# A change to a kernel

A Trainium2 kernel in Tile for eight cores. Each change is traced through the code before it is run; then its result is given, and at the end why.

## The reference

~~~python
import numpy as np
import jax
import jax.numpy as jnp
def _softmax(x, axis=-1):
    return jax.nn.softmax(x, axis=axis)
def _gelu(x):
    return jax.nn.gelu(x, approximate=True)
def _silu(x):
    return jax.nn.silu(x)
def _sigmoid(x):
    return jax.nn.sigmoid(x)
def _layernorm(x, axis=-1, eps=1e-05):
    m = jnp.mean(x, axis=axis, keepdims=True)
    v = jnp.var(x, axis=axis, keepdims=True)
    return (x - m) / jnp.sqrt(v + eps)
def _scatter_add(tgt, idx, src, axis=0):
    return tgt.at[idx].add(src)
def _segment_sum(src, seg, n):
    return jax.ops.segment_sum(src, seg, n)
kernel_name = 'mk_adaln_ffn_d1_seqx_r4_ec64cc'
def setup_float32(seed: int=0):
    np.random.seed(seed)
    _w = jnp.asarray
    def _rec_inputs():
        import jax
        import jax.numpy as jnp
        _rk = jax.random.key(0)
        x = -0.000125 + 0.9999 * jax.random.normal(jax.random.fold_in(_rk, 1), (64, 64, 1024), jnp.float32)
        _lenS = 64 - jax.random.randint(jax.random.fold_in(_rk, 7), (64,), 0, max(1, 64 // 4) + 1, jnp.int32)
        _lenS2 = 64 - jax.random.randint(jax.random.fold_in(_rk, 8), (64,), 0, max(1, 64 // 4) + 1, jnp.int32)
        cond_128 = 0.0061147 + 1.02565 * jax.random.normal(jax.random.fold_in(_rk, 11), (64, 128), jnp.float32)
        fside_S_0 = -0.022604 + 0.987366 * jax.random.normal(jax.random.fold_in(_rk, 12), (64,), jnp.float32)
        return (x, cond_128, fside_S_0)
    x, cond_128, fside_S_0 = _rec_inputs()
    def _L0_cond_setup():
        import jax, jax.numpy as jnp
        import numpy as np
        from jax import lax
        N, C_IN, L = (32, 64, 1024)
        C_OUT, K, GROUPS = (64, 9, 4)
        C_DIM, PAD, STRIDE = (128, 4, 1)
        key = jax.random.key(0)
        k1, k2, k3, k4, k5 = jax.random.split(key, 5)
        x = jax.random.normal(k1, (N, C_IN, L), dtype=jnp.float32)
        c = jax.random.normal(k2, (N, C_DIM), dtype=jnp.float32)
        weight = jax.random.normal(k3, (C_OUT, C_IN // GROUPS, K), dtype=jnp.float32)
        c_weight = jax.random.normal(k4, (C_OUT, C_DIM), dtype=jnp.float32)
        bias = jax.random.normal(k5, (C_OUT,), dtype=jnp.float32)
        return {'x': x, 'c': c, 'weight': weight, 'c_weight': c_weight, 'bias': bias}
    _L0_cond_all = _L0_cond_setup()
    _L0_cond_in = {k: v for k, v in _L0_cond_all.items() if k in ('weight', 'c_weight')}
    del _L0_cond_all
    def _L0_ffn_setup():
        import jax, jax.numpy as jnp
        import numpy as np
        B, S, D = (4, 512, 1024)
        NUM_EXPERTS, TOP_K = (3, 2)
        def _expert_outputs(h, w1, b1, w2, b2):
            pre = jnp.einsum('bsd,edf->ebsf', h, w1) + b1[:, None, None, :]
            act = jnp.stack([jnp.tanh(pre[0]), jax.nn.gelu(pre[1], approximate=False), jax.nn.silu(pre[2])])
            return jnp.einsum('ebsf,efd->ebsd', act, w2) + b2[:, None, None, :]
        key = jax.random.key(0)
        ks = jax.random.split(key, 8)
        scale_in = 1.0 / np.sqrt(D)
        scale_gate = 1.0 / np.sqrt(D + 1)
        return {'h': jax.random.normal(ks[0], (B, S, D), dtype=jnp.float32), 'gate_w': jax.random.uniform(ks[1], (D + 1, NUM_EXPERTS), minval=-scale_gate, maxval=scale_gate, dtype=jnp.float32), 'gate_b': jnp.zeros((NUM_EXPERTS,), dtype=jnp.float32), 'w1': jax.random.uniform(ks[2], (NUM_EXPERTS, D, D), minval=-scale_in, maxval=scale_in, dtype=jnp.float32), 'b1': jnp.zeros((NUM_EXPERTS, D), dtype=jnp.float32), 'w2': jax.random.uniform(ks[3], (NUM_EXPERTS, D, D), minval=-scale_in, maxval=scale_in, dtype=jnp.float32), 'b2': jnp.zeros((NUM_EXPERTS, D), dtype=jnp.float32)}
    _L0_ffn_all = _L0_ffn_setup()
    _L0_ffn_in = {k: v for k, v in _L0_ffn_all.items() if k in ('gate_w', 'gate_b', 'w1', 'b1', 'w2', 'b2')}
    del _L0_ffn_all
    return {'x': x, 'cond_128': cond_128, 'fside_S_0': fside_S_0, 'L0_cond_weight': _L0_cond_in['weight'], 'L0_cond_c_weight': _L0_cond_in['c_weight'], 'L0_ffn_gate_w': _L0_ffn_in['gate_w'], 'L0_ffn_gate_b': _L0_ffn_in['gate_b'], 'L0_ffn_w1': _L0_ffn_in['w1'], 'L0_ffn_b1': _L0_ffn_in['b1'], 'L0_ffn_w2': _L0_ffn_in['w2'], 'L0_ffn_b2': _L0_ffn_in['b2']}
def reference_float32(x, cond_128, fside_S_0, L0_cond_weight, L0_cond_c_weight, L0_ffn_gate_w, L0_ffn_gate_b, L0_ffn_w1, L0_ffn_b1, L0_ffn_w2, L0_ffn_b2):
    import jax
    import jax.numpy as jnp
    def _L0_cond_ref(x, c, weight, c_weight, bias):
        import jax, jax.numpy as jnp
        import numpy as np
        from jax import lax
        N, C_IN, L = (32, 64, 1024)
        C_OUT, K, GROUPS = (64, 9, 4)
        C_DIM, PAD, STRIDE = (128, 4, 1)
        out = lax.conv_general_dilated(x, weight, window_strides=(STRIDE,), padding=[(PAD, PAD)], dimension_numbers=('NCH', 'OIH', 'NCH'), feature_group_count=GROUPS)
        ctx = jnp.einsum('nd,od->no', c, c_weight)
        out = out + ctx[:, :, None] + bias[None, :, None]
        return out
    def _L0_ffn_ref(h, gate_w, gate_b, w1, b1, w2, b2):
        import jax, jax.numpy as jnp
        import numpy as np
        B, S, D = (4, 512, 1024)
        NUM_EXPERTS, TOP_K = (3, 2)
        def _expert_outputs(h, w1, b1, w2, b2):
            pre = jnp.einsum('bsd,edf->ebsf', h, w1) + b1[:, None, None, :]
            act = jnp.stack([jnp.tanh(pre[0]), jax.nn.gelu(pre[1], approximate=False), jax.nn.silu(pre[2])])
            return jnp.einsum('ebsf,efd->ebsd', act, w2) + b2[:, None, None, :]
        b, s, d = h.shape
        vision_len = int(s * 0.3)
        text_strength = jnp.mean(jnp.abs(h[:, vision_len:, :]), axis=(1, 2), keepdims=True)
        vision_strength = jnp.mean(jnp.abs(h[:, :vision_len, :]), axis=(1, 2), keepdims=True)
        modality_ratio = text_strength / (vision_strength + 1e-08)
        modality_ratio = jnp.broadcast_to(modality_ratio, (b, s, 1))
        router_input = jnp.concatenate([h, modality_ratio], axis=-1)
        gate_logits = router_input @ gate_w + gate_b
        gate_scores = jax.nn.softmax(gate_logits, axis=-1)
        top_val, top_idx = jax.lax.top_k(gate_scores, TOP_K)
        top_val = top_val / (jnp.sum(top_val, axis=-1, keepdims=True) + 1e-08)
        expert_out = _expert_outputs(h, w1, b1, w2, b2)
        moe_out = jnp.zeros_like(h)
        batch_idx = jnp.arange(b)
        for i in range(TOP_K):
            j = top_idx[:, 0, i]
            out_i = expert_out[j, batch_idx]
            moe_out = moe_out + top_val[..., i:i + 1] * out_i
        return moe_out
    x = x + _L0_ffn_ref(_L0_cond_ref(x, cond_128, L0_cond_weight, L0_cond_c_weight, fside_S_0), L0_ffn_gate_w, L0_ffn_gate_b, L0_ffn_w1, L0_ffn_b1, L0_ffn_w2, L0_ffn_b2)
    return x
_drawn_inputs = setup_float32
def setup_float32(seed=0):
    import zlib
    import numpy as np
    out = dict(_drawn_inputs(seed))
    spreads = {'L0_ffn_gate_b': (0.0, 0.504), 'L0_ffn_b1': (0.0, 0.798), 'L0_ffn_b2': (0.0, 0.1)}
    factors = {}
    for name, (base, spread) in spreads.items():
        noise = np.random.default_rng([zlib.crc32(name.encode()), seed]).standard_normal(out[name].shape)
        drawn = base * np.exp(spread * noise) if base else spread * noise
        out[name] = jnp.asarray(drawn.astype(out[name].dtype))
    for name, factor in factors.items():
        out[name] = (out[name] * factor).astype(out[name].dtype)
    return out
def setup_inputs():
    return {k: jnp.asarray(v).astype(jnp.bfloat16) for k, v in setup_float32(0).items()}
def reference(**inputs):
    out = reference_float32(**{k: v.astype(jnp.float32) for k, v in inputs.items()})
    return jax.tree.map(lambda v: v.astype(jnp.bfloat16), out)
~~~

## The kernel

This version passes the check below.

~~~python
import ml_dtypes
import numpy as np
from concourse import mybir, bass
from concourse.libnrt import TRN2_NUM_CORES_PER_NODE as NODE, PhysicalAddress, get_dma_mask_from_physical, logical_to_physical_core_id
from concourse.kernels.custom_comms.operand import DstId, remote_transfer
from concourse.kernels.custom_comms.mesh import tile_mesh_allgather_device
I32 = mybir.dt.int32
ET = mybir.EngineType
BF = mybir.dt.bfloat16
F32 = mybir.dt.float32
ALU = mybir.AluOpType
ACT = mybir.ActivationFunctionType
AX = mybir.AxisListType
def input_shard_spec():
    ax = ("core_a", "core_b", "hbm")
    return {"x": (ax, None, None), "cond_128": (ax, None)}
def consts():
    c = np.zeros((128, 200), np.float32)
    c[:, 0:128] = np.eye(128)
    c[:, 192:200] = 512 * np.arange(8)
    k = c[:, 128:192]
    g = np.arange(8) >= 2
    k[:8, 0:8] = np.arange(8) - np.array([6, 7] + [0] * 6)[:, None]
    k[:8, 8:16] = np.triu(np.ones((8, 8)), 1) * g[:, None] * g
    k[:8, 16:24] = g[:, None] == g
    k[:8, 36] = g
    k[:, 24:33] = [0, 0, 0, 2, 2, 2, 1, 1, 1]
    k[:8, 33] = np.arange(8)
    k[:, 34] = np.arange(128) % 64
    for r in range(4):
        k[32 * r + 8:32 * r + 11, 50:53] = np.eye(3)
    k[:, 38:46] = [2, 2, 4, 4, 6, 6, 8, 8]
    k[:, 46:50] = [1, 3, 5, 7]
    k[:, 56] = np.arange(128) // 16 % 2 == 0
    k[:, 57] = np.arange(128) // 16 % 2 == 1
    q = np.arange(128) % 32
    k[:, 58] = (q >= 4) & (q < 8)
    k[:, 59] = (q < 4) * 1.0 - k[:, 58]
    k[:, 60:64] = (q < 8)[:, None] & (q[:, None] % 4 == np.arange(4))
    return c.astype(ml_dtypes.bfloat16)
def cores(arm):
    lg = arm.logical % NODE
    ph = lambda q: logical_to_physical_core_id(q, arm.node_id_4, trn_type="TRN2")
    return lg % 8, ph(lg), lambda r: ph(lg - lg % 8 + r)
def kernel(tc, ins, outs):
    nc = tc.nc
    x, cond, cbias = ins["x"], ins["cond_128"], ins["fside_S_0"]
    cw, ccw = ins["L0_cond_weight"], ins["L0_cond_c_weight"]
    gw, gb = ins["L0_ffn_gate_w"], ins["L0_ffn_gate_b"]
    w1, b1, w2, b2 = ins["L0_ffn_w1"], ins["L0_ffn_b1"], ins["L0_ffn_w2"], ins["L0_ffn_b2"]
    out = outs[0]
    const_d = nc.inline_tensor(consts(), name="const_c")
    V = nc.vector
    OK = "the indices are computed in range"
    def load_regs(ap, eng, hi):
        return nc.values_load_multi_w_load_instructions(ap, engines=[eng], min_val=0, max_val=hi, skip_runtime_bounds_check_because=OK)[1]
    man = tc.manual_schedule(engines={ET.PE, ET.DVE, ET.Activation, ET.Pool})
    man.__enter__()
    man_sp = tc.manual_schedule(engines={ET.SP})
    man_sp.__enter__()
    with tc.sbuf_pool(name="cst", bufs=1) as cst, tc.sbuf_pool(name="wk", bufs=2) as wk:
        w1p_cm = tc.sbuf_pool(name="w1p", bufs=1)
        w1p = w1p_cm.__enter__()
        wn = cst.tile([64, 16, 9], BF, name="wn")
        nc.sync.dma_start(out=wn[:], in_=cw[:, :, :])
        cb = cst.tile([128, 200], BF, name="cb")
        nc.sync.dma_start(out=cb[:], in_=const_d[:])
        ident = cb[:, 0:128]
        xp = cst.tile([128, 4, 1040], BF, name="xp", tag="xp")
        warm = cst.tile([128, 512], BF, name="warm", tag="warm")
        V.memset(warm[:], 0.0)
        ones = cst.tile([128, 1], F32, name="ones")
        V.memset(ones[:], 1.0)
        b1r = cst.tile([128, 128], BF, name="b1r")
        V.memset(b1r[:], 0.0)
        V.memset(xp[:, :, 0:4], 0.0)
        V.memset(xp[:, :, 1028:1040], 0.0)
        hush = cst.tile([128, 2], F32, name="hush")
        nc.scalar.activation(hush[:, 0:1], ones[:], ACT.Exp)
        for p in range(4):
            nc.sync.dma_start(out=xp[:, p, 4:1028], in_=x[2 * p:2 * p + 2].rearrange("n c l -> (n c) l"))
        ccn = cst.tile([64, 128], BF, name="ccn", tag="ccn")
        nc.gpsimd.dma_start(out=ccn[:], in_=ccw[:, :])
        cn = cst.tile([8, 128], BF, name="cn", tag="cn")
        nc.gpsimd.dma_start(out=cn[:], in_=cond[:, :])
        biasb = cst.tile([1, 64], BF, name="biasb", tag="biasb")
        nc.gpsimd.dma_start(out=biasb[:], in_=cbias[:].unsqueeze(0))
        gwm = cst.tile([128, 8, 3], BF, name="gwm")
        nc.gpsimd.dma_start(out=gwm[:], in_=gw[0:1024, :].rearrange("(m s) e -> m s e", s=8))
        gwl = cst.tile([128, 3], BF, name="gwl")
        nc.gpsimd.dma_start(out=gwl[:], in_=gw[1024:1025, :].to_broadcast([128, 3]))
        gbb = cst.tile([128, 3], BF, name="gbb")
        nc.gpsimd.dma_start(out=gbb[:], in_=gb[:].unsqueeze(0).to_broadcast([128, 3]))
        nc.gpsimd.dma_start(out=b1r[0:12, :], in_=b1[:, 0:512].rearrange("e (j f) -> e j f", f=128))
        W1 = [w1p.tile([128, 3, 8, 512], BF, name=f"w1_{hf}") for hf in range(2)]
        def load_w1(hf, e):
            nc.sync.dma_start(out=W1[hf][:, e], in_=w1[e, :, 512 * hf:512 * hf + 512].rearrange("(m s) f -> m s f", s=8))
        for e in range(3):
            load_w1(0, e)
        b1b = cst.tile([128, 3, 1024], BF, name="b1b")
        nc.sync.dma_start(out=b1b[:], in_=b1[:, :].unsqueeze(0).to_broadcast([128, 3, 1024]))
        load_w1(1, 0)
        load_w1(1, 1)
        gwp = cst.tile([128, 8, 32], BF, name="gwp", tag="warm")
        nc.gpsimd.memset(gwp[:], 0.0)
        nc.gpsimd.tensor_copy(gwp[:, :, 8:11], gwm[:])
        hT = cst.tile([128, 8, 8, 64], BF, name="hT", tag="hT")
        h0lo = cst.tile([128, 8, 8], BF, name="h0lo")
        h0f = cst.tile([128, 8, 8], F32, name="h0f")
        A = cst.tile([128, 8, 2], F32, name="A")
        ctx = cst.tile([128, 64], BF, name="ctx")
        ones1 = cst.tile([1, 128], BF, name="ones1")
        cTr = cst.tile([128, 4, 32], BF, name="cTr")
        sel = cst.tile([128, 4, 128], BF, name="sel", tag="at00")
        wr = cst.tile([128, 9, 64], BF, name="wr")
        hs = cst.tile([128, 8, 6, 64], BF, name="hs")
        info = cst.tile([8, 1], F32, name="info")
        inft = cst.tile([128, 24], BF, name="inft")
        infb = inft[0:8, :]
        ir = cst.tile([1, 3, 8], I32, name="ir")
        ip = cst.tile([1, 4, 2], I32, name="ip")
        lgh = cst.tile([128, 2, 8, 64], BF, name="lgh", tag="at01")
        lgs = cst.tile([128, 2, 8, 64], BF, name="lgs")
        pa_cm, pb_cm = tc.psum_pool(name="pa", bufs=1), tc.psum_pool(name="pb", bufs=1, side="right")
        pa, pb = pa_cm.__enter__(), pb_cm.__enter__()
        if True:
            T = [(pa if i >= 2 else pb).tile([128, 2, 512], F32, name=f"T{i}") for i in range(4)]
            wa, wb = T[2], T[3]
            def heat(n):
                for _ in range(n):
                    nc.tensor.matmul(T[1][:, 1, :], warm[:, 0:128], warm[:], start=True, stop=True)
            wm = cst.tile([64, 9, 2, 16], BF, name="wm", tag="wm")
            ck = cst.tile([128, 64], F32, name="ck")
            V.tensor_copy(ck[:], cb[:, 128:192])
            for c in range(2):
                V.tensor_scalar(out=wm[:, :, c, :], in0=wn[:].rearrange("o i k -> o k i"), scalar1=ck[0:64, 56 + c:57 + c], scalar2=None, op0=ALU.mult)
            heat(7)
            V.memset(cTr[:], 0.0)
            V.memset(ones1[:], 1.0)
            B = cst.tile([8, 3], F32, name="B")
            M = cst.tile([8, 3], F32, name="M")
            H = cst.tile([8, 2, 4], F32, name="H")
            Lo = cst.tile([8, 3], F32, name="Lo")
            V.memset(B[:], 0.0)
            V.memset(M[:, 0:1], 4.0)
            V.memset(M[:, 2:3], 5.0)
            V.memset(H[:], 0.0)
            od = cst.tile([8, 2, 3, 8], F32, name="od")
            V.memset(od[:], 0.0)
            V.memset(Lo[:], 0.0)
            V.memset(inft[:], 0.0)
            V.tensor_copy(infb[:, 17:18], ck[0:8, 33:34])
            V.tensor_copy(inft[:, 20:23], ck[:, 50:53])
            V.tensor_copy(sel[:], cb[:, 188:192].unsqueeze(2).to_broadcast([128, 4, 128]))
            nc.tensor.matmul(wb[:, 1, 0:64], ccn[:], ident[0:64, 0:64], start=True, stop=True)
            nc.tensor.matmul(wb[:, 1, 64:72], cn[:], ident[0:8, 0:8], start=True, stop=True)
            for k in range(9):
                for r in range(4):
                    ps = T[2 + k // 5][32 * r:32 * r + 32, 0, 64 * (k % 5):64 * (k % 5) + 64]
                    nc.tensor.matmul(ps, wm[:, 8 - k].rearrange("o c i -> o (c i)"), ident[0:64, 0:64], start=True, stop=True, skip_group_check=True, tile_position=(0, 32 * r))
            heat(1)
            V.tensor_copy(wr[:, 0:5, :], wa[:, 0, 0:320].rearrange("p (k c) -> p k c", c=64))
            nc.scalar.copy(wr[:, 5:9, :], wb[:, 0, 0:256].rearrange("p (k c) -> p k c", c=64))
            cwT = cst.tile([128, 64], BF, name="cwT")
            chi = cst.tile([128, 64], BF, name="chi")
            clo = cst.tile([128, 64], F32, name="clo")
            nc.scalar.copy(cwT[:], wb[:, 1, 0:64])
            for h in range(2):
                nc.scalar.copy(cTr[:, h:4:2, 0:8].rearrange("m i (g p) -> m i g p", g=2), wb[:, 1, 64:72].rearrange("m (p i) -> m i p", i=2).unsqueeze(2).to_broadcast([128, 2, 2, 4]))
            nsel = cst.tile([128, 2, 128], BF, name="nsel", tag="wm")
            NM = cst.tile([128, 2, 6], F32, name="NM", tag="cn")
            NH = cst.tile([128, 2, 6], F32, name="NH")
            G = cst.tile([128, 2], F32, name="G")
            def context():
                cx = wa[:, 1, 0:64]
                nc.tensor.matmul(cx, cTr[:].rearrange("m r j -> m (r j)"), cwT[:], start=True, stop=False)
                nc.tensor.matmul(cx, ones1[:], biasb[:], start=False, stop=True)
                V.tensor_copy(chi[:], cx)
                V.tensor_scalar(out=clo[:], in0=cx, scalar1=ck[:, 58:59], scalar2=None, op0=ALU.mult)
                V.scalar_tensor_tensor(out=ctx[:], in0=chi[:], scalar=ck[:, 59:60], in1=clo[:], op0=ALU.mult, op1=ALU.add)
                V.tensor_copy(nsel[:], ident[:, 0:2].unsqueeze(2).to_broadcast([128, 2, 128]))
            for p in range(4):
                ps = T[2 * (p % 2):2 * (p % 2) + 2]
                for u in range(16):
                    if (p, u) == (0, 3):
                        context()
                    s0, s1 = max(0, u - 8), min(7, u)
                    for r in range(4):
                        nc.tensor.matmul(
                            ps[r // 2][:, r % 2, s0 * 32:(s1 + 1) * 32],
                            xp[32 * r:32 * r + 32, p, u:u + 1017:8],
                            wr[32 * r:32 * r + 32, 8 - u + s0:8 - u + s1 + 1, 32 * (r % 2):32 * (r % 2) + 32],
                            start=(u == 0), stop=False, skip_group_check=True)
                for r in range(4):
                    nc.tensor.matmul(ps[r // 2][:, r % 2, 0:256], sel[32 * r:32 * r + 32, p, :], ctx[32 * r:32 * r + 32, 32 * (r % 2):32 * (r % 2) + 32].unsqueeze(1).to_broadcast([32, 8, 32]), start=False, stop=True, skip_group_check=True)
                for n2 in range(2):
                    dst = hT[:, :, 2 * p + n2, :].rearrange("p s (h c) -> p h s c", h=2)
                    pv = ps[n2][:, :, 0:256].rearrange("p h (s c) -> p h s c", c=32)
                    if n2:
                        nc.scalar.copy(dst, pv)
                        nc.scalar.copy(h0f[:, 2 * p + 1, :], ps[1][:, 0, 0:256:32])
                        nc.scalar.copy(h0f[:, 2 * p, :], ps[0][:, 0, 0:256:32])
                    else:
                        V.tensor_copy(dst, pv)
                n = 2 * p
                junk = wk.tile([128, 8, 64], BF, name="junk", tag="t", bufs=3)
                for j, cs in enumerate((slice(0, 19), slice(19, 64))):
                    nc.scalar.activation(junk[:, :, cs], hT[:, :, n, cs], ACT.Abs, accum_out=A[:, n, j:j + 1])
                    V.tensor_reduce(out=A[:, n + 1, j:j + 1], in_=hT[:, :, n + 1, cs], op=ALU.add, axis=AX.XY, apply_absolute_value=True)
                nc.gpsimd.tensor_tensor(out=h0lo[:, n:n + 2, :], in0=h0f[:, n:n + 2, :], in1=hT[:, :, n:n + 2, 0].rearrange("p s n -> p n s"), op=ALU.subtract)
            g0, gs, RC, rows = T[2][0:8, 0, 256:259], T[2][0:8, 1, 256:258], T[3][0:8, 0, 256:262].rearrange("b (k e) -> b k e", k=2), T[3][0:1, 1, 256:280].rearrange("a (k b) -> a k b", k=3)
            zE = [T[0][:, 0, :], T[0][:, 1, :], T[1][:, 0, :]]
            logT = T[1][:, 1, :]
            todo = [(e, j, s) for e in range(3) for j in range(4) for s in range(8)]
            def fill(n):
                for _ in range(min(4 * n, len(todo))):
                    e, j, s = todo.pop(0)
                    f = slice(128 * j, 128 * j + 128)
                    nc.tensor.matmul(zE[e][:, f], W1[0][:, e, s, f], hT[:, s, 0:2, :].rearrange("m n c -> m (n c)"), start=(s == 0), stop=(s == 7), skip_group_check=True)
            fill(4)
            for s in range(8):
                nc.tensor.matmul(g0, hT[:, s, :, 0], gwm[:, s, :], start=(s == 0), stop=False, skip_group_check=True)
            for s in range(8):
                nc.tensor.matmul(g0, h0lo[:, :, s], gwm[:, s, :], start=False, stop=(s == 7), skip_group_check=True)
            for j in range(2):
                nc.tensor.matmul(gs[:, j:j + 1], A[:, :, j], ones[:], start=True, stop=True)
            for s in range(8):
                for g in (s % 4,):
                    nc.tensor.matmul(logT[32 * g:32 * g + 32, :], gwp[:, s, :], hT[:, s, :, :].rearrange("m n c -> m (n c)"), start=(s < 4), stop=(s >= 4), skip_group_check=True, tile_position=(0, 32 * g))
            fill(4)
            iota, tri, one8 = ck[0:8, 0:8], cb[0:8, 136:144], cb[0:8, 144:152]
            L = cst.tile([8, 3], F32, name="L")
            d = cst.tile([8, 8], F32, name="d")
            V.tensor_tensor(out=L[:], in0=g0, in1=gbb[0:8, :], op=ALU.add)
            V.tensor_scalar(out=d[:, 0:1], in0=gs[:, 0:1], scalar1=1.0 / (19 * 1024), scalar2=1e-8, op0=ALU.mult, op1=ALU.add)
            V.tensor_scalar(out=d[:, 1:2], in0=gs[:, 1:2], scalar1=1.0 / (45 * 1024), scalar2=None, op0=ALU.mult)
            V.tensor_scalar(out=L[:], in0=L[:], scalar1=d[:, 0:1], scalar2=None, op0=ALU.mult)
            V.reciprocal(d[:, 2:3], d[:, 0:1])
            V.scalar_tensor_tensor(out=L[:], in0=gwl[0:8, :], scalar=d[:, 1:2], in1=L[:], op0=ALU.mult, op1=ALU.add)
            V.tensor_tensor(out=info[:, 0:1], in0=d[:, 1:2], in1=d[:, 2:3], op=ALU.mult)
            Q = cst.tile([8, 3, 2], F32, name="Q")
            L0 = L[:, 0:1].to_broadcast([8, 2])
            V.tensor_tensor(out=Q[:, 0, :], in0=L0, in1=L[:, 1:3], op=ALU.is_ge)
            V.tensor_tensor(out=Q[:, 1:3, 0], in0=L0, in1=L[:, 1:3], op=ALU.is_lt)
            V.tensor_tensor(out=Q[:, 1, 1:2], in0=L[:, 1:2], in1=L[:, 2:3], op=ALU.is_ge)
            V.tensor_tensor(out=Q[:, 2, 1:2], in0=L[:, 1:2], in1=L[:, 2:3], op=ALU.is_lt)
            W = cst.tile([8, 3], F32, name="W")
            V.tensor_tensor(out=W[:], in0=Q[:, :, 0], in1=Q[:, :, 1], op=ALU.add)
            V.tensor_tensor(out=infb[:, 1:10].rearrange("b (k e) -> b k e", k=3), in0=W[:].unsqueeze(1).to_broadcast([8, 3, 3]),
                            in1=ck[0:8, 24:33].rearrange("b (k e) -> b k e", k=3), op=ALU.is_equal)
            X = infb[:, 1:4]
            nc.tensor.matmul(RC[:, 1, :], one8, X, start=True, stop=True)
            nc.tensor.matmul(RC[:, 0, :], tri, X, start=True, stop=True)
            b1t = T[2][:, 1, 288:300]
            b1c = cst.tile([128, 3, 4], F32, name="b1c", tag="biasb")
            fill(4)
            nc.tensor.matmul(b1t, b1r[:], ident[:, 0:12], start=True, stop=True)
            fill(4)
            logS = wk.tile([128, 512], F32, name="logS", tag="zb", bufs=4)
            nc.scalar.copy(logS[:], logT)
            nc.scalar.copy(b1c[:].rearrange("f e j -> f (e j)"), b1t)
            nc.scalar.copy(lgh[:, 0].rearrange("e n c -> e (n c)"), logS[:])
            nc.gpsimd.tensor_tensor(out=lgh[:, 1].rearrange("e n c -> e (n c)"), in0=logS[:], in1=lgh[:, 0].rearrange("e n c -> e (n c)"), op=ALU.subtract)
            V.tensor_copy(Lo[:, 1:2], X[:, 0:1])
            V.tensor_scalar(out=Lo[:, 0:1], in0=X[:, 0:1], scalar1=-1.0, scalar2=1.0, op0=ALU.mult, op1=ALU.add)
            lf = cst.tile([8, 3], F32, name="lf")
            lx = cst.tile([8, 3], F32, name="lx")
            t0 = cst.tile([8, 3], F32, name="t0")
            t1 = cst.tile([8, 3], F32, name="t1")
            V.tensor_tensor(out=od[:, 0], in0=RC[:, 1, :].unsqueeze(2).to_broadcast([8, 3, 8]), in1=ck[0:8, 38:46].unsqueeze(1).to_broadcast([8, 3, 8]), op=ALU.is_ge)
            V.tensor_tensor(out=od[:, 1, :, 0:4], in0=RC[:, 1, :].unsqueeze(2).to_broadcast([8, 3, 4]), in1=ck[0:8, 46:50].unsqueeze(1).to_broadcast([8, 3, 4]), op=ALU.is_equal)
            V.tensor_reduce(out=H[:, :, 1:4], in_=od[:], op=ALU.add, axis=AX.X)
            V.tensor_tensor(out=lf[:], in0=RC[:, 0, :], in1=H[:, 0, 1:4], op=ALU.is_equal)
            V.tensor_tensor(out=B[:, 1:3], in0=H[:, 0, 0:2], in1=H[:, 0, 1:3], op=ALU.add)
            V.tensor_scalar(out=M[:, 1:2], in0=H[:, 1, 1:2], scalar1=4.0, scalar2=None, op0=ALU.add)
            V.tensor_tensor(out=lx[:], in0=X, in1=lf[:], op=ALU.mult)
            V.tensor_tensor(out=t0[:], in0=RC[:, 0, :], in1=B[:], op=ALU.add)
            V.tensor_tensor(out=lf[:], in0=lf[:], in1=M[:], op=ALU.mult)
            V.scalar_tensor_tensor(out=t1[:], in0=H[:, 1, 1:4], scalar=1.0, in1=Lo[:], op0=ALU.subtract, op1=ALU.add)
            V.tensor_reduce(out=d[:, 3:4], in_=lx[:], op=ALU.add, axis=AX.X)
            V.tensor_tensor(out=t0[:], in0=t0[:], in1=lf[:], op=ALU.max)
            V.tensor_scalar(out=t1[:], in0=t1[:], scalar1=-1.0, scalar2=None, op0=ALU.mult)
            V.scalar_tensor_tensor(out=t0[:], in0=t0[:], scalar=ck[0:8, 36:37], in1=X, op0=ALU.mult, op1=ALU.mult)
            S = infb[:, 10:16].rearrange("b (k e) -> b k e", k=2)
            V.scalar_tensor_tensor(out=S[:, 0, :], in0=t1[:], scalar=d[:, 3:4], in1=Lo[:], op0=ALU.mult, op1=ALU.add)
            V.tensor_reduce(out=d[:, 4:5], in_=t0[:], op=ALU.add, axis=AX.X)
            V.tensor_tensor(out=t1[:], in0=X, in1=S[:, 0, :], op=ALU.add)
            oh = cst.tile([8, 2, 8], BF, name="oh")
            V.tensor_scalar(out=oh[:, 0, :], in0=iota, scalar1=d[:, 4:5], scalar2=None, op0=ALU.is_equal)
            V.tensor_scalar(out=oh[:, 1, :], in0=iota, scalar1=d[:, 4:5], scalar2=2.0, op0=ALU.is_equal, op1=ALU.mult)
            V.tensor_scalar(out=S[:, 1, :], in0=t1[:], scalar1=-1.0, scalar2=1.0, op0=ALU.mult, op1=ALU.add)
            nc.tensor.matmul(rows[:, 0, :], infb[:, 17:18], oh[:, 0, :], start=True, stop=True)
            for k in range(2):
                for e in range(1, 3):
                    nc.tensor.matmul(rows[:, 1 + k, :], S[:, k, e:e + 1], oh[:, e - 1, :], start=(e == 1), stop=(e == 2))
            fill(4)
            nmt = T[2][:, 1, 304:316]
            for h in range(2):
                nc.tensor.matmul(nmt[:, 6 * h:6 * h + 6], nsel[:, h, :], inft[:, 10:16], start=True, stop=True)
            nc.scalar.copy(NM[:].rearrange("f h c -> f (h c)"), nmt)
            fill(24)
            V.tensor_copy(ip[:], rows[:, 1:3, 0:8:2].rearrange("a k p -> a p k"))
            V.tensor_copy(ir[:], rows)
            rn = []
            for q in range(6):
                if q in (0, 2):
                    rn += load_regs(ir[0:1, 0, q:(6 if q else 2)], ET.DVE, 7)
                V.tensor_copy(hs[:, :, q, :], hT[:, :, bass.ds(rn[q], 1), :].rearrange("m s n c -> m s (n c)"))
            for q in range(6):
                V.tensor_copy(lgs[:, :, q, :], lgh[:, :, bass.ds(rn[q], 1), :].rearrange("e h n c -> e h (n c)"))
            V.tensor_copy(lgs[:, :, 6:8, :], lgh[:, :, 0:2, :])
            pk = ip[:].rearrange("a p k -> a (p k)")
            re = load_regs(pk[:, 0:2], ET.PE, 2)
            rd = load_regs(pk, ET.DVE, 2)
            rx = load_regs(ir[0:1, 2, 4:8], ET.DVE, 2)
            ra = load_regs(ir[0:1, 2, 5:8:2], ET.Activation, 2)
            sx = load_regs(ir[0:1, 2, 4:8], ET.SP, 2)
            rs = load_regs(ir[0:1, 0, 0:6], ET.SP, 7)
            V.tensor_copy(infb[:, 0:1], info[:])
            V.tensor_tensor(out=infb[:, 16:17], in0=info[:, 0:1], in1=infb[:, 0:1], op=ALU.subtract)
            nc.scalar.copy(lgs[0:8, 0, :, :], oh[:, 0, :].unsqueeze(2).to_broadcast([8, 8, 64]))
        nat = lambda p: (hs, 2 * p) if p < 3 else (hT, 0)
        lhs = lambda p, s: nat(p)[0][:, s, nat(p)[1]:nat(p)[1] + 2, :].rearrange("m n c -> m (n c)")
        one = lambda ap: ap.rearrange("m a f -> m (a f)")
        b1m = cst.tile([128, 1536], BF, name="b1m", tag="b1m")
        w1x, w2x, xr = {}, {}, {}
        W2 = [cst.tile([128, 3, 8, 512], BF, name=f"w2_{dh}") for dh in range(2)]
        b2b = cst.tile([128, 3, 1024], BF, name="b2b")
        def load_w1x(hf, p):
            w1x[hf, p] = cst.tile([128, 8, 520], BF, name=f"w1x{hf}{p}", tag="xp") if p == 3 else w1p.tile([128, 8, 512], BF, name=f"w1x{hf}{p}", tag="w1x")
            V.tensor_copy(w1x[hf, p][:, :, 0:512].unsqueeze(1), W1[hf][:, bass.ds(rx[2 * p - 3], 1), :, :])
        def load_w2(dh, e):
            nc.sync.dma_start(out=W2[dh][:, e], in_=w2[e, :, 512 * dh:512 * dh + 512].rearrange("(j p) d -> p j d", p=128))
        def load_w2x(dh, p):
            tag, w = (("hT", 512), ("xp", 520))[dh]
            w2x[dh, p] = cst.tile([128, 8, w], BF, name=f"w2x{dh}{p}", tag=tag)
            nc.scalar.copy(w2x[dh, p][:, :, 0:512].unsqueeze(1), W2[dh][:, bass.ds(ra[p - 2], 1), :, :])
        def load_xr(p):
            xr[p] = cst.tile([128, 1024], BF, name=f"xr{p}", tag="b1m") if p % 2 else wk.tile([128, 1024], BF, name="xr", tag="xr", bufs=4)
            if p == 3:
                nc.sync.dma_start(out=xr[p][:], in_=x[0:2].rearrange("n c l -> (n c) l"))
            else:
                for h in range(2):
                    nc.sync.dma_start(out=xr[p][64 * h:64 * h + 64, :], in_=x[bass.ds(rs[2 * p + h], 1)].rearrange("n c l -> (n c) l"))
        def load_b1m(cs, src, r):
            for h in range(2):
                nc.sync.dma_start(out=b1m[64 * h:64 * h + 64, cs], in_=b1[bass.ds(sx[r + h], 1), src].to_broadcast([64, src.stop - src.start]))
        load_w1(1, 2)
        load_b1m(slice(0, 1024), slice(0, 1024), 0)
        load_b1m(slice(1024, 1536), slice(512, 1024), 2)
        for dh in range(2):
            for e in range(3):
                load_w2(dh, e)
        nc.sync.dma_start(out=b2b[:], in_=b2[:, :].unsqueeze(0).to_broadcast([128, 3, 1024]))
        zn = []
        for e in range(3):
            zn.append(wk.tile([128, 512], F32, name=f"zn{e}", tag="xr", bufs=4))
            nc.scalar.copy(zn[e][:], zE[e])
            z4 = zn[e][:].rearrange("f (j t) -> f j t", t=128)
            nc.gpsimd.tensor_tensor(out=z4, in0=z4, in1=b1c[:, e].unsqueeze(2).to_broadcast([128, 4, 128]), op=ALU.add)
        pa_cm.__exit__(None, None, None)
        pb_cm.__exit__(None, None, None)
        pz_cm, po_cm = tc.psum_pool(name="pz", bufs=2), tc.psum_pool(name="po", bufs=2, side="right")
        pz, po = pz_cm.__enter__(), po_cm.__enter__()
        K = cst.tile([128, 4, 3], F32, name="K")
        C = cst.tile([128, 4, 2, 3], F32, name="C")
        C2 = cst.tile([128, 4, 2], F32, name="C2")
        ti = cst.tile([128, 4, 18], F32, name="ti")
        rowf = cst.tile([128, 4], F32, name="rowf")
        def gates_mm(pz):
            gt = pz.tile([128, 4, 32], F32, name="gt", bufs=1)
            for p in range(4):
                for h in range(2):
                    nc.tensor.matmul(gt[:, p, 0:23], lgs[:, h, 2 * p:2 * p + 2, :].rearrange("e i c -> e (i c)"), inft[:, 0:23], start=(h == 0), stop=(h == 1))
            return gt
        lg = cst.tile([128, 4, 3], F32, name="lg")
        t3 = cst.tile([128, 4, 3], F32, name="t3")
        mx = cst.tile([128, 4, 1], F32, name="mx")
        E = cst.tile([128, 4, 3], F32, name="E")
        bc3 = lambda a: a.to_broadcast([128, 4, 3])
        def gates_1(gt):
            V.tensor_copy(ti[:], gt[:, :, 0:18])
            V.tensor_tensor(out=lg[:], in0=gt[:, :, 20:23], in1=gbb[:].unsqueeze(1).to_broadcast([128, 4, 3]), op=ALU.add)
            V.scalar_tensor_tensor(out=rowf[:], in0=gt[:, :, 17], scalar=64.0, in1=ck[:, 34:35].to_broadcast([128, 4]), op0=ALU.mult, op1=ALU.add)
            V.tensor_tensor(out=ti[:, :, 0:1], in0=ti[:, :, 0:1], in1=ti[:, :, 16:17], op=ALU.add)
            V.tensor_tensor(out=t3[:], in0=gwl[:].unsqueeze(1).to_broadcast([128, 4, 3]), in1=bc3(ti[:, :, 0:1]), op=ALU.mult)
            V.tensor_tensor(out=lg[:], in0=lg[:], in1=t3[:], op=ALU.add)
            V.tensor_reduce(out=mx[:], in_=lg[:], op=ALU.max, axis=AX.X)
            V.tensor_tensor(out=lg[:], in0=lg[:], in1=bc3(mx[:]), op=ALU.subtract)
            nc.scalar.activation(E[:], lg[:], ACT.Exp)
            nc.scalar.activation(hush[:, 1:2], ones[:], ACT.Tanh)
        def gates_2():
            sc = cst.tile([128, 4, 8], F32, name="sc")
            c = lambda i: sc[:, :, i:i + 1]
            e = lambda i: E[:, :, i:i + 1]
            V.tensor_tensor(out=c(1), in0=e(0), in1=e(1), op=ALU.max)
            V.tensor_tensor(out=c(0), in0=e(0), in1=e(1), op=ALU.min)
            V.tensor_reduce(out=c(3), in_=E[:], op=ALU.add, axis=AX.X)
            V.tensor_tensor(out=c(2), in0=c(1), in1=e(2), op=ALU.min)
            V.tensor_tensor(out=c(4), in0=c(1), in1=e(2), op=ALU.max)
            V.reciprocal(c(3), c(3))
            V.tensor_tensor(out=c(5), in0=c(0), in1=c(2), op=ALU.max)
            V.tensor_tensor(out=sc[:, :, 4:6], in0=sc[:, :, 4:6], in1=c(3).to_broadcast([128, 4, 2]), op=ALU.mult)
            V.scalar_tensor_tensor(out=c(6), in0=c(4), scalar=1e-8, in1=c(5), op0=ALU.add, op1=ALU.add)
            V.reciprocal(c(6), c(6))
            V.tensor_tensor(out=sc[:, :, 4:6], in0=sc[:, :, 4:6], in1=c(6).to_broadcast([128, 4, 2]), op=ALU.mult)
            V.tensor_tensor(out=K[:], in0=ti[:, :, 4:7], in1=bc3(c(4)), op=ALU.mult)
            V.tensor_tensor(out=t3[:], in0=ti[:, :, 7:10], in1=bc3(c(5)), op=ALU.mult)
            V.tensor_tensor(out=K[:], in0=K[:], in1=t3[:], op=ALU.add)
            V.tensor_tensor(out=C[:], in0=ti[:, :, 10:16].rearrange("t p (k e) -> t p k e", k=2), in1=K[:].unsqueeze(2).to_broadcast([128, 4, 2, 3]), op=ALU.mult)
            V.tensor_scalar(out=C2[:], in0=C[:, :, :, 2], scalar1=0.5, scalar2=None, op0=ALU.mult)
        def gates_nat():
            V.tensor_reduce(out=G[:], in_=C[:, 3], op=ALU.add, axis=AX.X)
            V.tensor_copy(C[:, 3], ti[:, 3, 10:16].rearrange("t (k e) -> t k e", k=2))
            V.tensor_scalar(out=C2[:, 3], in0=C[:, 3, :, 2], scalar1=0.5, scalar2=None, op0=ALU.mult)
            V.tensor_scalar(out=NH[:], in0=NM[:], scalar1=0.5, scalar2=None, op0=ALU.mult)
        every = cst.tile([128, 8, 4], F32, name="every")
        rowi = cst.tile([128, 8, 4], I32, name="rowi")
        rowj = cst.tile([128, 2, 8], I32, name="rowj")
        rowl = cst.tile([128, 4, 4], I32, name="rowl")
        def share_rows():
            tile_mesh_allgather_device(tc, every[:], rowf[:], "R p f -> S p R f", replica_groups=[list(range(8))])
        def row_index():
            V.tensor_tensor(out=rowi[:], in0=every[:], in1=cb[:, 192:200].unsqueeze(2).to_broadcast([128, 8, 4]), op=ALU.add)
            for dh in range(2):
                V.tensor_scalar(out=rowj[:, dh], in0=rowi[:, :, 2], scalar1=2.0, scalar2=float(dh), op0=ALU.mult, op1=ALU.add)
            V.tensor_copy(rowl[:], rowi[:, 4:8, :])
        actT = {(p, k): cst.tile([128, 8, 128], BF, name=f"at{p}{k}", tag=f"at{p}{k}") for p in range(4) for k in range(2)}
        units = [(0, p, k) for p in range(3) for k in range(2)] + [(1, p, k) for p, k in ((0, 0), (0, 1), (2, 0), (2, 1), (3, 1), (1, 0), (1, 1), (3, 0))]
        zt, at = {}, {}
        mixed = lambda p, k: p >= 2 and k == 1
        def l1_mm(u):
            hf, p, k = u
            z = zt[u] = pz.tile([128, 512], F32, name="z", bufs=3)
            for s in range(8):
                st = dict(start=(s == 0), stop=(s == 7))
                if mixed(p, k):
                    st["skip_group_check"] = True
                    nc.tensor.matmul(z[0:64, :], lhs(p, s)[:, 0:64], one(W1[hf][:, bass.ds(re[2 * p + 1], 1), s, :]), **st)
                    nc.tensor.matmul(z[64:128, :], lhs(p, s)[:, 64:128], w1x[hf, p][:, s, 0:512], **st)
                else:
                    nc.tensor.matmul(z[:], lhs(p, s), one(W1[hf][:, bass.ds(re[2 * p + k], 1), s, :]), **st)
        zbs = {}
        def l1_bias(u):
            hf, p, k = u
            f = slice(512 * hf, 512 * hf + 512)
            zb = zbs[u] = wk.tile([128, 512], F32, name="zb", tag="zb", bufs=4)
            bias = (b1m[:, f] if p == 2 else b1m[:, 1024:1536]) if mixed(p, k) else one(b1b[:, bass.ds(rd[2 * p + k], 1), f])
            V.tensor_tensor(out=zb[:], in0=zt[u][:], in1=bias, op=ALU.add)
        def acts(zb, use, p, ks, us):
            new = lambda name, bufs: wk.tile([128, 512], BF, name=name, bufs=bufs)
            s = []
            if 2 in use:
                t = new("t", 3)
                nc.scalar.activation(t[:], zb(2)[:], ACT.Tanh, scale=0.5)
                for k in ks:
                    s.append(new("s", 2))
                    V.tensor_scalar(out=s[-1][:], in0=t[:], scalar1=C2[:, p, k:k + 1], scalar2=C2[:, p, k:k + 1], op0=ALU.mult, op1=ALU.add)
                for b in s:
                    nc.gpsimd.tensor_tensor(out=b[:], in0=b[:], in1=zb(2)[:], op=ALU.mult)
            a = [new("af", LAG + 3) for _ in ks]
            for n, e in enumerate(x for x in use if x < 2):
                t = new("t", 3)
                nc.scalar.activation(t[:], zb(e)[:], ACT.Tanh if e == 0 else ACT.Gelu)
                for k, b in zip(ks, a):
                    c = C[:, p, k, e:e + 1]
                    if n:
                        V.scalar_tensor_tensor(out=b[:], in0=t[:], scalar=c, in1=b[:], op0=ALU.mult, op1=ALU.add)
                    else:
                        V.tensor_scalar(out=b[:], in0=t[:], scalar1=c, scalar2=None, op0=ALU.mult)
            for i, u in enumerate(us):
                if s:
                    nc.gpsimd.tensor_tensor(out=a[i][:], in0=a[i][:], in1=s[i][:], op=ALU.add)
                at[u] = a[i]
        def l1_act(u):
            hf, p, k = u
            acts(lambda e: zbs[u], {0: (0, 1), 1: (1, 2)}[k] if p < 2 else (0, 1, 2), p, [k], [u])
        four = lambda ap: ap.rearrange("f (j t) -> f j t", t=128)
        parts = [(0, 0, slice(0, 128)), (1, 0, slice(0, 64)), (1, 1, slice(64, 128))]
        nat_s = []
        def nat_2():
            t = wk.tile([128, 512], BF, name="t", bufs=3)
            nc.scalar.activation(t[:], zn[2][:], ACT.Tanh, scale=0.5)
            nat_s.extend(wk.tile([128, 512], BF, name="s", bufs=2) for _ in range(2))
            for k, h, c in parts:
                m = NH[:, h, 3 * k + 2:3 * k + 3]
                V.tensor_scalar(out=four(nat_s[k][:])[:, :, c], in0=four(t[:])[:, :, c], scalar1=m, scalar2=m, op0=ALU.mult, op1=ALU.add)
            for b in nat_s:
                nc.gpsimd.tensor_tensor(out=b[:], in0=b[:], in1=zn[2][:], op=ALU.mult)
        def nat_01(e):
            a = [actT[3, k][:, 0:4, :] for k in range(2)]
            t = wk.tile([128, 512], BF, name="t", bufs=3)
            nc.scalar.activation(t[:], zn[e][:], ACT.Gelu if e else ACT.Tanh)
            for k, h, c in parts:
                m = NM[:, h, 3 * k + e:3 * k + e + 1]
                V.scalar_tensor_tensor(out=a[k][:, :, c], in0=four(t[:])[:, :, c], scalar=m, in1=(a[k] if e else four(nat_s[k][:]))[:, :, c], op0=ALU.mult, op1=ALU.add)
        def l1_tr(u):
            hf, p, k = u
            tp = po.tile([128, 4, 128], BF, name="tp")
            for j in range(4):
                nc.tensor.transpose(tp[:, j, :], at[u][:, 128 * j:128 * j + 128], ident[:])
            nc.scalar.copy(actT[p, k][:, 4 * hf:4 * hf + 4, :], tp[:])
        xbs = {}
        def xbias(p, exs=(0, 1, 2), cols=slice(0, 1024)):
            if 0 in exs:
                xbs[p] = wk.tile([128, 1024], F32, name="xb")
            xb = xbs[p]
            for ex in exs:
                V.scalar_tensor_tensor(out=xb[:, cols], in0=b2b[:, ex, cols], scalar=K[:, p, ex:ex + 1], in1=(xr[p] if ex == 0 else xb)[:, cols], op0=ALU.mult, op1=ALU.add)
        LAG = 4
        for i, u in enumerate(units):
            l1_mm(u)
            if i == 1:
                re += load_regs(pk[:, 2:8], ET.PE, 2)
            if i == 0:
                gt = gates_mm(pz)
                l1_bias(u)
                gates_1(gt)
            elif i == 1:
                l1_bias(u)
                gates_2()
                l1_act(units[0])
            else:
                if i == 2:
                    load_w1x(0, 2)
                l1_bias(u)
                l1_act(units[i - 1])
            if i == 8:
                gates_nat()
            if i == 6:
                load_w1x(1, 2)
                load_xr(0)
            if i == 7:
                load_w1x(1, 3)
            if i >= LAG and i != 9:
                for j in range(i - LAG - (i == 10), i - LAG + 1):
                    l1_tr(units[j])
            if i == 13:
                l1_tr(units[10])
            if i == 11:
                load_xr(1)
        l1_act(units[-1])
        share_rows()
        xbias(0)
        w1p_cm.__exit__(None, None, None)
        man_sp.__exit__(None, None, None)
        rows = out[:, :, :].rearrange("n c l -> (n c) l")
        halves = rows.rearrange("b (h l) -> (b h) l", h=2)
        first = out[:, :, :].rearrange("(r q) c l -> (q c) r l", q=8)[0:128]
        with tc.sbuf_pool(name="rvp", bufs=1) as rvp:
            rv = [rvp.tile([128, 7, 1024], BF, name=f"rv{p}") for p in range(4)]
            with tc.collective(replica_groups=[list(range(8))], shared_outs=[t[:] for t in rv], sems=9) as cc:
                def send(p, dh, sl, sem, ob):
                    for arm in tc.SwitchCoreId([ET.Pool, ET.SP] if p >= 2 or dh else [ET.Pool], n=4 * NODE):
                        r, ps, of = cores(arm)
                        if r:
                            pa = PhysicalAddress.from_phys(of(0))
                            cc.remote_dma_fused([remote_transfer(dst_ids=[DstId(rid=pa.rid, pnc=pa.pnc)], dma_engine_mask=get_dma_mask_from_physical(ps, of(0)),
                                                                 remote_sem=(cc.sems[8] if sl.stop == 1024 and p == 3 and r > 3 else sem).sem, src=ob[:, sl], dst=rv[p][:, r - 1, sl])])
                            continue
                        engines_from = lambda a, b: sum(bin(get_dma_mask_from_physical(of(q), ps)).count("1") for q in range(a, b))
                        total = engines_from(1, 8)
                        if (p, dh) == (0, 0):
                            cc.wait_entry_barrier(synchronizes=[ob[:, sl]])
                        if p < 2 and sl.stop < 1024 or p == 2 and sl.stop % 512:
                            continue
                        if p == 3:
                            own = {512: slice(0, 768), 768: slice(768, 1024)}.get(sl.start)
                            if own:
                                mark(nc.sync.dma_start(out=first[:, 0, own], in_=ob[:, own]))
                            for q, s in ((slice(1, 4), sem), (slice(4, 8), cc.sems[8])) if sl.stop == 1024 else ((slice(1, 8), sem),):
                                v = rv[p][:, q.start - 1:q.stop - 1, sl]
                                cc.wait_inc(s, engines_from(q.start, q.stop), acquire=[v])
                                mark(nc.sync.dma_start(out=first[:, q, sl], in_=v))
                            if sl.start < 512:
                                slide(2, {0: (6,), 256: (7,)}[sl.start], slice(512, 1024))
                            continue
                        if p == 2:
                            view, index, w, n = halves, lambda q: rowj[:, dh, q:q + 1], slice(512 * dh, 512 * dh + 512), 2 * total
                        else:
                            view, index, w, n = rows, lambda q: rowi[:, q, p:p + 1], slice(0, 1024), (2 + p) * total
                        if p < 2 or dh:
                            scatter(rows, rowi[:, 0, p:p + 1], ob[:])
                        cc.wait_inc(sem, n, acquire=[rv[p][:, :, w]])
                        if (p, dh) == (2, 1):
                            scatter(rows, rowi[:, 4, p:p + 1], rv[p][:, 3, :])
                        for q in range(1, 5 if p < 2 else 4):
                            scatter(view, index(q), rv[p][:, q - 1, w])
                        slide(p, (5,) if (p, dh) == (2, 1) else (5, 6, 7), w)
                def slide(p, ranks, w):
                    for q in ranks:
                        for h in range(2):
                            mark(nc.sync.dma_start(out=rows[bass.ds(rr[h][(q - 4) * 4 + p], 64), w], in_=rv[p][64 * h:64 * h + 64, q - 1, w]))
                def scatter(view, index, data):
                    mark(nc.gpsimd.indirect_dma_start(view, bass.IndirectOffsetOnAxis(ap=index, axis=0), data, None))
                def mark(w):
                    tc.add_to_no_dep_group("rows", w.ins)
                    tc.declare_no_dep(w.ins, group="rows", reason="each rank, position and half writes rows of its own")
                late = units[11:]
                def l1_late():
                    u = late.pop(0) if late else None
                    if u:
                        l1_tr(u)
                obs, ot = {}, {}
                pieces = [(0, 0, 512), (0, 512, 512), (1, 0, 512), (1, 512, 256), (1, 768, 256)] + [(p, c0, 256) for p in (2, 3) for c0 in range(0, 1024, 256)]
                for i, (p, c0, w) in enumerate(pieces):
                    dh, sl = c0 // 512, slice(c0, c0 + w)
                    xb = xbs[p]
                    if not c0:
                        obs[p] = wk.tile([128, 1024], BF, name="ob")
                    ob = obs[p]
                    if p == 3:
                        order = (0, 1) if dh * 512 == c0 else (1, 0)
                        parts2 = [((po, pz)[n], k, c0) for n, k in enumerate(order)]
                    elif p == 2:
                        parts2 = [] if c0 % 512 else [(None, k, c0 + d) for k in ((1, 0) if dh else (0, 1)) for d in (0, 256)]
                    else:
                        parts2 = [((po, pz)[i % 2], 0, c0), (None, 1, c0)]
                    for n, (pool, k, q0) in enumerate(parts2):
                        if p == 2 and n < 2:
                            pool = (po, pz)[n]
                        if pool:
                            ot[p, q0] = pool.tile([128, 512], F32, name="o") if pool is po else pool.tile([128, 512], F32, name="z", bufs=3)
                        o, first_k = ot[p, q0], pool is not None
                        c = slice(q0 % 512, q0 % 512 + w)
                        if n == len(parts2) // 2:
                            l1_late()
                        for j in range(8):
                            st = dict(start=(j == 0 and first_k), stop=(j == 7 and (p == 3 or not first_k)), skip_group_check=True)
                            lower = one(W2[dh][:, bass.ds(re[2 * p + k], 1), j, c])
                            if not mixed(p, k):
                                nc.tensor.matmul(o[:, 0:w], actT[p, k][:, j, :], lower, **st)
                            else:
                                nc.tensor.matmul(o[0:64, 0:w], actT[p, k][:, j, 0:64], lower, **st)
                                nc.tensor.matmul(o[64:128, 0:w], actT[p, k][:, j, 64:128], w2x[dh, p][:, j, c], **st)
                        if p == 3:
                            V.scalar_tensor_tensor(out=(ob if n else xb)[:, sl], in0=o[:, 0:w], scalar=G[:, k:k + 1], in1=xb[:, sl], op0=ALU.mult, op1=ALU.add)
                    o = ot[p, c0]
                    l1_late()
                    if p < 3:
                        V.tensor_tensor(out=ob[:, sl], in0=o[:, 0:w], in1=xb[:, sl], op=ALU.add)
                    send(p, dh, sl, cc.sems[p if p < 2 else 2 + dh if p == 2 else 4 + c0 // 256], ob)
                    if i == 0:
                        nat_2()
                        xbias(1, (0,))
                        for q in range(2, 4):
                            load_xr(q)
                        row_index()
                        rr = [load_regs(rowl[64 * h:64 * h + 1, :, :].rearrange("a q p -> a (q p)"), ET.SP, 4096 - 64) for h in range(2)]
                    if i == 1:
                        xbias(1, (1, 2))
                    if i in (2, 3, 4):
                        xbias(2, (i - 2,))
                    if i in (4, 6):
                        nat_01(i // 2 - 2)
                    if i in (6, 7, 8):
                        xbias(3, (i - 6,), slice(0, 1024 if i == 6 else 512))
                    if i == 9:
                        xbias(3, (1, 2), slice(512, 1024))
                    if (p, c0) == (1, 0):
                        load_w2x(0, 2)
                        load_w2x(1, 2)
                    if (p, c0) == (2, 256):
                        load_w2x(0, 3)
                    if (p, c0) == (3, 0):
                        load_w2x(1, 3)
        pz_cm.__exit__(None, None, None)
        po_cm.__exit__(None, None, None)
    man.__exit__(None, None, None)
~~~

## The check

Each version is built for the chip and then run in the instruction-level simulator with its race detector on. The run must end, and the outputs must be finite and agree with the reference within bounds. A version can fail by a data race, a semaphore race, a deadlock, NaN or inf, wrong values, a read of memory that it has not written, or a refusal by the build. The simulator fills memory that was never written with NaN and refuses most reads of bytes that still belong to an earlier tile. Tile gives a tile its slot at its first write; tiles of one tag take their slots in the order in which the code first writes them, while other ready work may be reordered; a deadlock over slots is found when the kernel is built.

## Change 1, to the kernel above

~~~diff
--- before.py
+++ after.py
@@ -327,7 +327,7 @@
         W2 = [cst.tile([128, 3, 8, 512], BF, name=f"w2_{dh}") for dh in range(2)]
         b2b = cst.tile([128, 3, 1024], BF, name="b2b")
         def load_w1x(hf, p):
-            w1x[hf, p] = cst.tile([128, 8, 520], BF, name=f"w1x{hf}{p}", tag="xp") if p == 3 else w1p.tile([128, 8, 512], BF, name=f"w1x{hf}{p}", tag="w1x")
+            w1x[hf, p] = cst.tile([128, 8, 520], BF, name=f"w1x{hf}{p}", tag="xp") if (hf, p) == (1, 2) else w1p.tile([128, 8, 512], BF, name=f"w1x{hf}{p}", tag="w1x")
             V.tensor_copy(w1x[hf, p][:, :, 0:512].unsqueeze(1), W1[hf][:, bass.ds(rx[2 * p - 3], 1), :, :])
         def load_w2(dh, e):
             nc.sync.dma_start(out=W2[dh][:, e], in_=w2[e, :, 512 * dh:512 * dh + 512].rearrange("(j p) d -> p j d", p=128))
@@ -426,7 +426,7 @@
                 V.tensor_scalar(out=rowj[:, dh], in0=rowi[:, :, 2], scalar1=2.0, scalar2=float(dh), op0=ALU.mult, op1=ALU.add)
             V.tensor_copy(rowl[:], rowi[:, 4:8, :])
         actT = {(p, k): cst.tile([128, 8, 128], BF, name=f"at{p}{k}", tag=f"at{p}{k}") for p in range(4) for k in range(2)}
-        units = [(0, p, k) for p in range(3) for k in range(2)] + [(1, p, k) for p, k in ((0, 0), (0, 1), (2, 0), (2, 1), (3, 1), (1, 0), (1, 1), (3, 0))]
+        units = [(0, p, k) for p in range(3) for k in range(2)] + [(1, p, k) for p, k in ((2, 1), (3, 1), (2, 0), (0, 0), (0, 1), (1, 0), (1, 1), (3, 0))]
         zt, at = {}, {}
         mixed = lambda p, k: p >= 2 and k == 1
         def l1_mm(u):
@@ -524,16 +524,17 @@
                 if i == 2:
                     load_w1x(0, 2)
                 l1_bias(u)
+                if i == 5:
+                    load_w1x(1, 3)
                 l1_act(units[i - 1])
             if i == 8:
                 gates_nat()
+            if i == 3:
+                load_w1x(1, 2)
             if i == 6:
-                load_w1x(1, 2)
                 load_xr(0)
-            if i == 7:
-                load_w1x(1, 3)
-            if i >= LAG and i != 9:
-                for j in range(i - LAG - (i == 10), i - LAG + 1):
+            for j in {5: (), 6: (), 7: (1, 2), 8: (3, 4)}.get(i, (i - LAG,)):
+                if j >= 0:
                     l1_tr(units[j])
             if i == 13:
                 l1_tr(units[10])
~~~

### Trace

1. The diff, hunk by hunk.
 - `load_w1x`: the tile with `tag="xp"` in `cst` is now the (1,2) copy. The (0,2) and (1,3) copies share the single slot of tag `w1x` in `w1p`.
 - `units`: the hf=1 order becomes (2,1),(3,1),(2,0),(0,0),(0,1),(1,0),(1,1),(3,0), at positions 6 to 13.
 - Loop: `load_w1x(1, 3)` moves to i=5, between `l1_bias` and `l1_act`. `load_w1x(1, 2)` moves from i=6 to i=3. `gates_nat()` stays at i=8.
 - Transposes: the LAG rule becomes a dict, with none at 5 and 6, (1,2) at 7, (3,4) at 8, else i-4.

2. Is any unit transposed twice or never? The trips give i=4: 0; 5 and 6: none; 7: 1,2; 8: 3,4; 9: 5; 10: 6; 11: 7; 12: 8; 13: 9, then 10 by the kept `if i == 13`. Units 11, 12 and 13 are left to `late = units[11:]`. The fourteen are covered once each.

3. Can the `af` slots lock? `new("af", LAG + 3)` gives 7. Act n is coded at trip n+1 and needs tile n-7 released by its transpose.
 - Act 7 (i=8) needs tile 0, transposed at i=4.
 - Act 8 (i=9) needs tile 1, transposed at i=7.
 - Act 10 (i=11) needs tile 3, transposed at i=8.
 - Act 12 (i=13) needs tile 5, transposed at i=9.
 - Act 13 (after the loop) needs tile 6, transposed at i=10.
 At i=7, with acts 0 to 6 coded and only tile 0 transposed, six are live. Every release precedes its need.

4. Do the paired transposes exhaust `tp`? `po` has 2 slots, and each `l1_tr` ends with `nc.scalar.copy(actT..., tp[:])`. At i=8 the transposes of units 3 and 4 take the slots of units 1 and 2, whose ScalarE copies were coded at i=7. No copy waits for a later transpose. The `z` slots are three, each freed by its own trip's `l1_bias`, which has not moved behind anything that needs a later matmul.

5. Slot `w1x`: (0,2) is written at i=2 and read by `l1_mm` of unit 5, (0,2,1). At i=5 `l1_mm(u)` is coded first, then `load_w1x(1, 3)`, so the old copy's last reader is already in the PE stream when the VectorE copy waits for the slot. Unit 7, (1,3,1), reads the new copy at i=7. The write precedes that read and the name `w1x[1, 3]` exists by then. Shape [128,8,512] matches the tag's other tile.

6. Slot `xp`: the (1,2) copy at i=3 replaces the convolution input, all of whose matmuls precede. Its reader is unit 6, (1,2,1), at i=6. `w2x[1, 2]` takes the slot from piece (1,0) onward, after that reader. The 520-wide shape is the old one, 8·520 = 4·1040 elements, so space does not change. The column range used is still `0:512`.

7. Is W1[1] loaded by i=3? The source `W1[hf][:, bass.ds(rx[1], 1), :, :]` may be any expert. All three `load_w1(1, e)` calls are coded before the loop, the last on the SP queue ahead of `load_b1m`. Tile orders the copy behind those DMAs, so it can only be late. The SP queue needs nothing from trip 3 at that point.

8. Biases: the mixed units of hf=1, now 6 and 7, read `b1m[:, 512:1024]` and `b1m[:, 1024:1536]`. `xr1`, which reuses tag `b1m`, is loaded at i=11, after both. `re` indices 2p+k up to 7 are all loaded at i=1, before any unit needing them.

9. Which unit's activation meets which version of the gates? `l1_act(units[i - 1])` runs inside the branch at trip i; `if i == 8: gates_nat()` follows it in the same trip. At i=8, units[7] is now (1,3,1). So the order on VectorE is `l1_bias` of unit 8, then `acts(..., p=3, [1], ...)` for unit 7, then `gates_nat`.

10. What does unit 7 then read? `acts` uses `C[:, p, k, e:e + 1]` and `C2[:, p, k:k + 1]` with p=3. `gates_2` filled them as `ti[:, :, 10:16]` times K, that is selector times token gate. Only `gates_nat` replaces them: it sums the gate into `G` and then does `V.tensor_copy(C[:, 3], ti[:, 3, 10:16]...)`, leaving a bare 0/1 selector. The reads come before the write in program order, so the dependency tracking keeps them before it and no race is involved. Unit 7 gets gate-scaled activations. In the earlier order (1,3,1) sat at position 10 and its act was coded at i=11, after the replacement; unit (1,3,0) at 13 still is.

11. Is the gate applied again? For p=3 the second layer ends in `V.scalar_tensor_tensor(... in0=o[:, 0:w], scalar=G[:, k:k + 1], ...)`. The first half of `actT[3, 1]` comes from `nat_01` with `NM`, an ungated selector. So for position 3, k=1, hidden columns 512 to 1023 enter with gate times G, the gate squared, while columns 0 to 511 enter with the gate once. G cannot be split by half, so nothing divides the surplus out.

12. Does the error show? The gates are normalised top-2 weights, equal to 1 or 0 for confident tokens, where squaring is harmless; tokens with a gap of a few logits have gates such as 0.3 or 0.7. The convolution sums 144 unit products, so h is of order 12 or more, pre-activations of order 8, and half of a Gelu or Silu expert's output is of order 2. At gate 0.5 the surplus removes about a quarter of that, comparable with x itself. Position 3 is a quarter of every core's rows, so many outputs are off by far more than bf16 rounding. A tanh expert gives less, but each half slot carries its own batches' experts.

13. Weighing: slots, transposes, loads and registers close, and nothing is read unwritten, so the build and run should finish with finite numbers. The fault in steps 9 to 11 is certain on every schedule, because program order fixes which C is read. The forecast is finite but wrong values in the rows of position 3.

Verdict before the run: it gives wrong values (chance of passing: 4 in 100).

### Result

The version gave wrong values.

~~~text
AssertionError: relative error 2.175288e-02 > 2e-2
assert 0.021752880183928566 < 0.02
~~~

## Trying a fix

Steps 9 to 11 found this: relative error 2.175288e-02 against the bound 2e-2 fits the squared gate of unit 7, (1,3,1). `gates_nat` has to precede that unit's act at i=8, so it belongs at i=7, behind unit 6's act, which reads position 2 only.

~~~diff
--- before.py
+++ after.py
@@ -528,5 +528,5 @@
                     load_w1x(1, 3)
                 l1_act(units[i - 1])
-            if i == 8:
+            if i == 7:
                 gates_nat()
             if i == 3:
~~~

With `gates_nat` coded at i=7, units 7 and 13 both read the bare selectors of `C[:, 3]` and `C2[:, 3]`, and G applies the gate once. Its inputs come from `gates_2` at i=1 and `NM` before the loop. No tile, slot or transpose changes. A second value fault within the small excess over the bound is the remaining risk; biases, expert copies and transposes recount cleanly, so a pass is likely. Chance of passing: 94 in 100.

The patched version passed the check.

The run confirms that moving `gates_nat` to i=7 is enough under this check; the patched version was not run on a chip. It cures the fault and gives up no part of the change. By the code, any trip from 1 to 7 would serve, as `gates_2` is coded earlier in trip 1 and no act before unit 7's reads `C[:, 3]`; only trip 7 was run. The forecast's "Its inputs come from `gates_2` at i=1" leaves out `ti`, which `gates_1` fills at i=0. No run tested the change's other hunks alone.

## Why change 1 failed

The rule is in the code: for position 3, `C[:, 3]` must already be the bare selector when layer one reads it, because layer two applies `G`. Before the change, index 10 protected (1,3,1): its activation came in trip 11, after the rewrite. The arithmetic is the program's own, so a chip would apply the gate twice in the same way (not run).

The trace in hindsight. The forecast was right, and steps 9 to 11 decided it. Step 12's size estimate is a guess at scale: the run missed the bound only narrowly, and the message does not show how many rows differ. Its gates of 0.3 and 0.7 also do not belong to a gap of a few logits: they need a gap of about 0.85, while a gap of 3 gives about 0.05 and 0.95. Step 8 says that the `re` indices are all loaded at i=1; indices 0 and 1 are loaded before the loop, which changes nothing in its conclusion. The finite result settles that the build, slot and unwritten-read doubts of steps 3 to 8 did not fail first. The patched version keeps the new order, slots and transposes and passes, which agrees with those steps.

To carry over. When a list of work units is reordered, check each unit against every in-place rewrite tied to a fixed trip number, such as `gates_nat` on `C[:, 3]`: dependency tracking preserves program order, even when that order is the wrong one.
